# A change to a kernel

A Trainium2 kernel in raw Bass. Each change is traced through the code before it is run; then its result is given, and at the end why.

## The inputs

The reference program's inputs, by name, type and shape:

~~~text
x: float32 [64, 128, 512]
ctx_2048: float32 [64, 128, 512]
L0_attn_Wq: float32 [512, 512]
L0_attn_bq: float32 [512]
L0_attn_Wk: float32 [512, 512]
L0_attn_bk: float32 [512]
L0_attn_Wv: float32 [512, 512]
L0_attn_bv: float32 [512]
L0_attn_Wo: float32 [512, 512]
L0_attn_bo: float32 [512]
L0_xattn_Wi: float32 [1536, 16]
L0_xattn_bi: float32 [16]
L0_xattn_Wf: float32 [1536, 16]
L0_xattn_bf: float32 [16]
L0_xattn_ln_scale: float32 [512]
L0_ffn_select_weight: float32 [8, 512, 8]
L0_ffn_select_mean_diff: float32 [8, 512]
L0_ffn_imp_center: float32 [8]
L0_ffn_imp_slope: float32 [8]
L0_ffn_lora_update: float32 [8, 512, 8]
L0_ffn_lora_degen: float32 [8, 512, 8]
L0_ffn_bias_w: float32 [8, 512]
L0_ffn_debias_w: float32 [8, 512]
~~~

## The kernel

This version passes the check below. Parts that the changes do not touch are left out, as marked.

~~~python
from collections import namedtuple
from contextlib import ExitStack
import concourse.bass as bass
from concourse import mybir
ALU = mybir.AluOpType
ACT = mybir.ActivationFunctionType
AX_X = mybir.AxisListType.X
F32 = mybir.dt.float32
F32R = mybir.dt.float32r
BF16 = mybir.dt.bfloat16
P = 128
NT = 64
E = 512
CH = E // P
H = 16
D = E // H
# ... lines 17 to 23 stand in the diff
NW = 2 * NX * NR + NX
NL = NX * NR + NX
# ... lines 26 to 34 stand in the diff
    def older(self, n):
        return Tile(self.k - n, self.regs, self.dma, self.u)
    def parity(self):
        return self.k % 2
    def real(self):
        return self.regs is not None or 0 <= self.k < NT
    def index(self):
        return self.k if self.u is None else self.u * 2 + self.k
def upto(tile, back=0):
    if tile.regs is None:
        return min(max(tile.k + 1 - back, 0), NT)
    return tile.regs[tile.k + 1 - back]
# ... lines 47 to 56 left out
def bass_decoder(nc, x, ctx, wq, wk, wv, wo, bqkv, bo, rope, ident, mask_l, mask_r, head_rows,
                 w_gate, b_gate, ln_scale, w_expert, debias, degen, expert_rows, out):
    with ExitStack() as stack:
        def sb(name, shape, dt=F32):
            return stack.enter_context(nc.sbuf_tensor(name, shape, dt))
        def sem(name):
            return stack.enter_context(nc.semaphore(name))
        w_high = [sb(f"w{n}_high", [P, CH, E], F32R) for n in "qkvo"]
        w_low = [sb(f"w{n}_low", [P, CH, E], F32R) for n in "qkvo"]
        bias3 = sb("bias3", [P, 3 * E], BF16)
        bias_mid = sb("bias_mid", [1, 3 * E], BF16)
        ones_bf = sb("ones_bf", [P, P], BF16)
        ones_f = sb("ones_f", [P, P])
# ... lines 70 to 80 stand in the diff
        wx_prod = sb("wx_prod", [P, CH, NW])
        wx_shift = sb("wx_shift", [P, NW])
        degen_sb = sb("degen_sb", [NL, E])
        xrow_sb = sb("xrow_sb", [P, 3, NX])
        half_neg = sb("half_neg", [P, H])
        xb = [sb(f"xb{i}", [P, E]) for i in range(2)]
        xr = [sb(f"xr{i}", [P, E]) for i in range(2)]
        x_high = sb("x_high", [P, CH, P], F32R)
        x_low = sb("x_low", [P, CH, P], F32R)
        QT = sb("QT", [P, E])
        KT = sb("KT", [P, E])
        VT = sb("VT", [P, E])
        VG = sb("VG", [P, CH, P])
# ... lines 94 to 98 left out
        O_high = sb("O_high", [P, E], F32R)
        O_low = sb("O_low", [P, E], F32R)
        r1 = sb("r1", [P, E])
        st1 = sb("st1", [P, 6])
        mv1 = sb("mv1", [P, 2])
        ve1 = sb("ve1", [P, 1])
        rs1 = sb("rs1", [P, 1])
        x1 = [sb(f"x1_{i}", [P, E]) for i in range(2)]
        cb = [sb(f"cb{i}", [P, E]) for i in range(2)]
# ... lines 108 to 114 stand in the diff
        g_ln = sb("g_ln", [H, P])
# ... lines 116 to 122 stand in the diff
        HT = sb("HT", [P, CH, P])
        Hs = sb("Hs", [P, CH, TW])
        h_abs = sb("h_abs", [P, H])
        h_n1 = sb("h_n1", [P, H])
        h_n2 = sb("h_n2", [P, H])
        h_nn = sb("h_nn", [P, H])
        sq = sb("sq", [P, H, D])
        h_var = sb("h_var", [P, H])
        h_ve = sb("h_ve", [P, H])
# ... lines 132 to 137 left out
        x2 = [sb(f"x2_{i}", [P, E]) for i in range(2)]
# ... lines 139 to 159 left out
        y3 = [sb(f"y3_{i}", [P, E]) for i in range(2)]
# ... lines 161 to 163 left out
        rs3 = sb("rs3", [P, 1])
        nm3 = sb("nm3", [P, 1])
        yo = sb("yo", [P, E])
        quad = stack.enter_context(nc.psum_tensor("quad", [P, 4, 512], F32))
        bank = {i: stack.enter_context(nc.psum_tensor(f"bank{i}", [P, 512], F32)) for i in range(4, 8)}
        once = """const_in w_in bias_step prod_set shift_ps scale_set
            shift_set pads_set high_set low_set center_set mean_set""".split()
# ... lines 171 to 177 stand in the diff
            x2T_ps x2T_sb F_ps fz_sb fz2_sb fn1_sb fn2_sb fn3_sb fs_sb fu_sb fv_sb fe_sb fe1_sb
            gate_sb gmax_sb gkey_sb gkmax_sb oh_sb L_sb LT_ps LT_sb Y_ps y3_sb st3_sb mv3_sb
            ve3_sb rs3_sb nm3_sb yo_sb""".split()
        four = "Dx_sb Dm_sb C_sb".split()
        two = "x_in c_in r_in mb_in".split()
        semaphores = {n: sem(n) for n in once + each + ["y_out", "m_out"]}
        semaphores |= {n: [sem(f"{n}{j}") for j in range(4)] for n in four}
        semaphores |= {n: [sem(f"{n}{j}") for j in range(2)] for n in two}
        s = namedtuple("Semaphores", semaphores)(**semaphores)
        w_in = [[Dx[0][:, i].rearrange("p c n -> p (c n)") for i in range(CH)],
                [Dx[1][:, i].rearrange("p c n -> p (c n)") for i in range(CH)],
                [Mb[0][:, 4 * c:4 * c + 4, :].rearrange("p g n -> p (g n)") for c in range(CH)],
                [Mb[1][:, 4 * c:4 * c + 4, :].rearrange("p g n -> p (g n)") for c in range(CH)]]
        bias_in = [t[0:1, :] for t in (y3[0], y3[1], yo)]
# ... lines 192 to 198 stand in the diff
        ]
        CONST_IN = 16 * len(consts)
        def flat(t):
            return t[:].rearrange("p w v n -> p (w v n)")
        def chunks(t):
            return t[:].rearrange("p c n -> p (c n)")
        def edge(eng, t, *pairs):
            if t.regs is None:
                for semaphore, back in pairs:
                    eng.wait_ge(semaphore, upto(t, back))
# ... lines 209 to 220 left out
        block = stack.enter_context(nc.Block())
        @block.sync
        def _(sp):
            sp.wait_ge(s.center_set, 1)
            for dst, src in consts:
                sp.dma_start(dst, src).then_inc(s.const_in, 16)
            def load_x(t):
                for w in range(4):
                    rows = xb[t.parity()][32 * w:32 * w + 32, :]
                    sp.dma_start(rows, x_v[t.index(), w]).then_inc(
                        s.x_in[t.parity()], 16)
            def load_res(t):
                sp.dma_start(xr[t.parity()][:], x[t.index()]).then_inc(s.r_in[t.parity()], 16)
            def load_ctx(t):
                sp.dma_start(cb[t.parity()][:], ctx[t.index()]).then_inc(s.c_in[t.parity()], 16)
            def store(t):
                sp.wait_ge(s.yo_sb, upto(t))
                sp.dma_start(out[t.index()], yo[:]).then_inc(s.y_out, 16)
            def spread_M(t):
                sp.wait_ge(s.M_sb, upto(t))
                edge(sp, t, (s.Dx_sb[3], 2))
                sp.dma_start(m_dram[t.parity()], M_row[:]).then_inc(s.m_out, 16)
                sp.wait_ge(s.m_out, stored(t.older(-1)))
                sp.dma_start(Mb[t.parity()][:], m_dram[t.parity()].unsqueeze(0).broadcast_to([P, H, P])).then_inc(
# ... lines 245 to 248 left out
            for n, w in enumerate((wq, wk, wv, wo)):
                for c in range(CH):
                    sp.dma_start(w_in[n][c], w[c * P:(c + 1) * P]).then_inc(s.w_in, 16)
            load_x(Tile(1))
            def step(a):
                n2, n1, c, f = a.older(-2), a.older(-1), a.older(1), a.older(6)
                if n2.real():
                    sp.wait_ge(s.xT_ps, upto(n2, 2))
                    load_x(n2)
                if n1.real():
                    sp.wait_ge(s.r1_sb, upto(n1, 2))
# ... lines 260 to 264 left out
                if n1.real():
                    sp.wait_ge(s.c1_sb, upto(n1, 2))
                    load_ctx(n1)
            steps(sp, step, NT - 2)
            sp.wait_ge(s.y_out, 16 * NT)
        @block.tensor
        def _(pe):
            mm = nc.tensor.matmul
            def transposes(dst, src):
                for c in range(CH):
                    last = nc.tensor.transpose(dst[:, c * P:(c + 1) * P], src[:, c * P:(c + 1) * P], id_sb[:])
                return last
            def bias(b, n):
                mm(bank[b][:], ones_bf[:], bias3[:, n * E:(n + 1) * E], start=True, stop=False)
            def product(b, high, low, n, first):
                for c in range(CH):
                    mm(bank[b][:], high[:, c, :], w_high[n][:, c, :], start=first and c == 0, stop=False)
                    mm(bank[b][:], high[:, c, :], w_low[n][:, c, :], start=False, stop=False)
                for c in range(CH):
                    last = mm(bank[b][:], low[:, c, :], w_high[n][:, c, :], start=False, stop=c == CH - 1)
                return last
            def p_xT(t):
# ... lines 287 to 292 stand in the diff
                if t.k == 0 and t.regs is None:
                    pe.wait_ge(s.low_set, 4)
                pe.wait_ge(s.xlow_sb, upto(t))
                edge(pe, t, (s.xhigh_sb, 0), (s.VT_sb, 1), (s.VG_sb, 1), (s.fn1_sb, 5))
                bias(4, 0)
                product(4, x_high, x_low, 0, False).then_inc(s.q_ps, 1)
            def p_k(t):
                pe.wait_ge(s.x2T_sb, upto(t, 4))
                edge(pe, t, (s.xhigh_sb, 0), (s.xlow_sb, 0), (s.Hs_sb, 3), (s.y3_sb, 6), (s.LT_sb, 6))
                bias(6, 1)
                product(6, x_high, x_low, 1, False).then_inc(s.k_ps, 1)
            def p_v(t):
                pe.wait_ge(s.fn1_sb, upto(t, 4))
                edge(pe, t, (s.xhigh_sb, 0), (s.xlow_sb, 0), (s.VG_sb, 1), (s.QT_sb, 0))
                bias(4, 2)
                product(4, x_high, x_low, 2, False).then_inc(s.v_ps, 1)
            def p_VG(t):
                pe.wait_ge(s.VT_sb, upto(t))
                edge(pe, t, (s.QT_sb, 0), (s.fn1_sb, 4))
                transposes(bank[4], VT).then_inc(s.VG_ps, 1)
            def a_S(t):
                for j in range(4):
# ... lines 315 to 321 stand in the diff
                        for w in range(4):
                            rows = slice(32 * w, 32 * w + 32)
                            last = mm(quad[32 * c:32 * c + 32, w, 32 * v:32 * v + 32], QT[rows, cols], KT[rows, cols],
                                      start=False, stop=True, skip_group_check=True, tile_position=(32 * w, 32 * c))
                last.then_inc(s.S_ps, 1)
            def a_O(t):
# ... lines 328 to 334 stand in the diff
                            rows = slice(32 * c, 32 * c + 32)
                            last = mm(quad[32 * w:32 * w + 32, c, 32 * v:32 * v + 32], VG[rows, v, 32 * w:32 * w + 32],
                                      PT[rows, w, v, :], start=True, stop=True, skip_group_check=True,
                                      tile_position=(32 * c, 32 * w))
                last.then_inc(s.O_ps, 1)
            def a_proj(t):
                pe.wait_ge(s.Olow_sb, upto(t))
                edge(pe, t, (s.Ohigh_sb, 0), (s.cT_sb, 0), (s.xlow_sb, -1), (s.x1T_sb, 1))
                high = O_high[:].rearrange("p (c n) -> p c n", n=P)
                low = O_low[:].rearrange("p (c n) -> p c n", n=P)
                product(5, high, low, 3, True).then_inc(s.proj_ps, 1)
            def m_cT(t):
                pe.wait_ge(s.c_in[t.parity()], landed(t, 1))
                edge(pe, t, (s.xlow_sb, 0), (s.r1_sb, 1), (s.x1T_sb, 1))
                transposes(bank[5], cb[t.parity()]).then_inc(s.cT_ps, 1)
            def m_x1T(t):
                pe.wait_ge(s.x1_sb, upto(t))
                edge(pe, t, (s.cT_sb, 0), (s.xlow_sb, -1), (s.r1_sb, 0))
                transposes(bank[5], x1[t.parity()]).then_inc(s.x1T_ps, 1)
            def m_gate(t):
# ... lines 355 to 370 stand in the diff
                edge(pe, t, (s.x1T_sb, 0), (s.cT_sb, 0), (s.sub_sb, -1), (s.Ohigh_sb, -1), (s.Olow_sb, -1))
                for n in range(CH):
                    for j in range(4):
                        rows = slice(32 * j, 32 * j + 32)
                        last = mm(quad[:, j, n * P:(n + 1) * P], cT[t.parity()][rows, n, :], x1T[t.parity()][rows, n, :],
                                  start=True, stop=True)
                last.then_inc(s.QK_ps, 1)
            def m_HT(t):
# ... lines 379 to 385 stand in the diff
                        last = mm(bank[7][32 * j:32 * j + 32, n * P:(n + 1) * P], c1[t.parity()][:, 4 * n + j, :],
                                  Dx[t.parity()][:, j, n, :], start=True, stop=True, skip_group_check=True,
                                  tile_position=(0, 32 * j))
# ... lines 389 to 399 stand in the diff
                edge(pe, t, (s.Hs_sb, -1), (s.y3_sb, 2), (s.KT_sb, -3), (s.LT_sb, 2))
                transposes(bank[6], x2[t.parity()]).then_inc(s.x2T_ps, 1)
            def x_F(t):
                pe.wait_ge(s.x2T_sb, upto(t))
                pe.wait_ge(s.QT_sb, upto(t, -4))
                edge(pe, t, (s.VT_sb, -3), (s.VG_sb, -3))
                for c in range(CH):
                    last = mm(bank[4][:, 0:NW], x2T[:, c, :], wx_sb[:, c, :], start=(c == 0), stop=(c == CH - 1))
                last.then_inc(s.F_ps, 1)
            def x_LT(t):
                pe.wait_ge(s.L_sb, upto(t))
                pe.wait_ge(s.KT_sb, upto(t, -5))
# ... lines 412 to 419 stand in the diff
            pe.wait_ge(s.pads_set, PADS)
            for _ in range(WARM):
                mm(bank[5][:, 0:P], ones_bf[:], ones_bf[:], start=True, stop=True)
            for c in range(CH):
                last = mm(bank[4][:, 0:NW], ones_f[:], wx_prod[:, c, :], start=(c == 0), stop=(c == CH - 1))
            last.then_inc(s.shift_ps, 1)
# ... lines 426 to 432 stand in the diff
                    m_gate(c)
                if b.real():
                    a_S(b)
# ... lines 436 to 439 left out
                if d.real():
                    m_H(d)
                if b.real():
# ... lines 443 to 460 stand in the diff
                    p_k(a)
                if c.real():
                    m_QK(c)
# ... lines 464 to 471 left out
        def _(act):
            go = nc.scalar.activation
            def p_xT(t):
                act.wait_ge(s.xT_ps, upto(t))
                edge(act, t, (s.q_ps, 1), (s.k_ps, 1), (s.v_ps, 1))
                go(chunks(x_high), bank[5][:], ACT.Copy).then_inc(s.xhigh_sb, 1)
            def p_VG(t):
                act.wait_ge(s.VG_ps, upto(t))
                edge(act, t, (s.O_ps, 1))
                go(chunks(VG), bank[4][:], ACT.Copy).then_inc(s.VG_sb, 1)
            def a_exp(t):
                act.wait_ge(s.sub_sb, upto(t))
                edge(act, t, (s.sum_sb, 1), (s.PT_sb, 1))
                go(flat(ex), flat(ex), ACT.Exp).then_inc(s.ex_sb, 1)
            def a_O(t):
                act.wait_ge(s.O_ps, upto(t))
                edge(act, t, (s.proj_ps, 1))
                go(O_high[:].rearrange("p (g c n) -> p c g n", c=4, n=2),
                   quad[:, :, 0:P].rearrange("p c (g n) -> p c g n", n=2), ACT.Copy).then_inc(s.Ohigh_sb, 1)
            def m_cT(t):
                act.wait_ge(s.cT_ps, upto(t))
                edge(act, t, (s.gate_ps, 2), (s.QK_ps, 2))
                go(chunks(cT[t.parity()]), bank[5][:], ACT.Copy).then_inc(s.cT_sb, 1)
            def m_HT(t):
                act.wait_ge(s.HT_ps, upto(t))
                edge(act, t, (s.H_ps, 1))
                go(chunks(HT), bank[7][:], ACT.Copy).then_inc(s.HT_sb, 1)
            def m_x1T(t):
                act.wait_ge(s.x1T_ps, upto(t))
                edge(act, t, (s.gate_ps, 2), (s.QK_ps, 2))
                go(chunks(x1T[t.parity()]), bank[5][:], ACT.Copy).then_inc(s.x1T_sb, 1)
# ... lines 503 to 511 stand in the diff
                edge(act, t, (s.Fs_sb, 1))
                go(g_neg[:], gs[32:GW, :], ACT.Relu, scale=-1.0)
                act.wait_ge(s.gexp_sb, upto(t))
                go(g_ln[:], g_exp[32:GW, :], ACT.Ln, bias=1.0).then_inc(s.gln_sb, 1)
# ... lines 516 to 522 stand in the diff
                    act.wait_ge(s.mb_in[t.parity()], landed(t, 1))
                    act.wait_ge(s.acol_sb, upto(t))
                    act.wait_ge(s.HT_ps, upto(t, 2))
                for n in range(CH):
                    h = 4 * n + j
                    last = go(Dx[t.parity()][:, j, n, :], Mb[t.parity()][:, h, :], ACT.Exp,
                              bias=a_col[t.parity()][:, h:h + 1], scale=-1.0)
                last.then_inc(s.Dx_sb[j], 1)
# ... lines 531 to 540 stand in the diff
                go(h_abs[:].rearrange("p (c j) -> p c j", j=4), Hs[:, :, P:TW], ACT.Abs).then_inc(s.habs_sb, 1)
            def r_sq(t):
                act.wait_ge(s.Hs_sb, upto(t))
                edge(act, t, (s.hvar_sb, 1))
                go(sq[:].rearrange("p (c j) d -> p c (j d)", j=4), Hs[:, :, 0:P], ACT.Square, scale=float(D) ** -0.5).then_inc(s.sq_sb, 1)
            def x_x2T(t):
                act.wait_ge(s.x2T_ps, upto(t))
                edge(act, t, (s.F_ps, 1))
                go(chunks(x2T), bank[6][:], ACT.Copy).then_inc(s.x2T_sb, 1)
            def x_exp(t):
                act.wait_ge(s.fv_sb, upto(t))
                edge(act, t, (s.fe1_sb, 1))
                go(f_e[:], f_v[:], ACT.Exp, scale=-1.0).then_inc(s.fe_sb, 1)
            def x_LT(t):
                act.wait_ge(s.LT_ps, upto(t))
                edge(act, t, (s.Y_ps, 1))
                go(LT[:], bank[6][0:NL, 0:P], ACT.Copy).then_inc(s.LT_sb, 1)
            def x_yo(t):
# ... lines 559 to 561 left out
                go(yo[:], y3[t.parity()][:], ACT.Identity, bias=nm3[:], scale=rs3[:]).then_inc(s.yo_sb, 1)
            nc.scalar.preload_act_table_set("natural_log_exp_and_others")
            act.wait_ge(s.const_in, CONST_IN)
            act.wait_ge(s.w_in, 16 * 4 * CH)
            act.wait_ge(s.scale_set, 1)
            for n in range(4):
                for c in range(CH):
                    last = go(w_high[n][:, c, :], w_in[n][c], ACT.Copy)
# ... lines 570 to 613 left out
        def _(pool):
            tt = nc.gpsimd.tensor_tensor
            def p_xres(t):
                pool.wait_ge(s.r_in[t.parity()], landed(t, 1))
                pool.wait_ge(s.r1_sb, upto(t, 2))
                tt(xr[t.parity()][:], xr[t.parity()][:], bo_sb[:], ALU.add).then_inc(s.xres_sb, 1)
            def a_scale(t):
                pool.wait_ge(s.rec_sb, upto(t))
                tt(ex[:], ex[:], w_rec[:].unsqueeze(3).broadcast_to([P, 4, 4, 32]), ALU.mult).then_inc(s.exn_sb, 1)
            def m_mask(t, j):
                pool.wait_ge(s.pads_set, PADS)
                pool.wait_ge(s.Dx_sb[j], upto(t))
                nc.gpsimd.affine_select(Dx[t.parity()][:, j], Dx[t.parity()][:, j], compare_op=ALU.is_ge, fill=0.0, base=0,
                                        pattern=[[0, CH], [1, P]],
                                        channel_multiplier=-1).then_inc(s.Dm_sb[j], 1)
            def m_c1(t):
                pool.wait_ge(s.acol_sb, upto(t))
# ... lines 631 to 637 stand in the diff
                edge(pool, t, (s.y1_sb, 1))
                tt(h_rs[:], h_ve[:], half_neg[:], ALU.pow).then_inc(s.hrs_sb, 1)
            def r_y2(t):
                pool.wait_ge(s.y1_sb, upto(t))
# ... lines 642 to 648 stand in the diff
                edge(pool, t, (used, 1))
                tt(rs[:], ve[:], half_neg[:, 0:1], ALU.pow).then_inc(rs_sem, 1)
            def r_nn(t):
                pool.wait_ge(s.pads_set, PADS)
                pool.wait_ge(s.hn1_sb, upto(t))
                nc.gpsimd.tensor_scalar(h_n2[:], h_n1[:], ML_EPS, 1e18, ALU.add, ALU.min).then_inc(s.hn2_sb, 1)
                pool.wait_ge(s.hn2_sb, upto(t))
                edge(pool, t, (s.hve_sb, 1))
                tt(h_nn[:], h_n2[:], h_n2[:], ALU.mult).then_inc(s.hnn_sb, 1)
            def x_score(t):
                pool.wait_ge(s.fn3_sb, upto(t))
                tt(f_s[:], f_sc[:], f_n3[:], ALU.mult).then_inc(s.fs_sb, 1)
                pool.wait_ge(s.fs_sb, upto(t))
                tt(f_u[:], f_s[:], xrow_sb[:, 0, :], ALU.subtract).then_inc(s.fu_sb, 1)
                pool.wait_ge(s.fu_sb, upto(t))
                edge(pool, t, (s.fe_sb, 1))
                tt(f_v[:], f_u[:], xrow_sb[:, 1, :], ALU.mult).then_inc(s.fv_sb, 1)
            def x_nm(t):
                edge(pool, t, (s.yo_sb, 1))
                pool.wait_ge(s.pads_set, PADS)
                pool.wait_ge(s.rs3_sb, upto(t))
                nc.gpsimd.tensor_scalar(nm3[:], mv3[:, 0:1], rs3[:], -1.0, ALU.mult, ALU.mult).then_inc(s.nm3_sb, 1)
            pool.wait_ge(s.const_in, CONST_IN)
            nc.gpsimd.memset(half_neg[:], -0.5).then_inc(s.pads_set, 1)
# ... lines 673 to 686 stand in the diff
                last = tt(w_low[3][:, c, :], w_in[3][c], w_high[3][:, c, :], ALU.subtract)
# ... lines 688 to 705 stand in the diff
                if e.real():
                    x_score(e)
                if c.real():
                    r_nn(c)
                    r_pow(c)
                if f.real():
                    rsqrt(f, ve3, rs3, s.ve3_sb, s.rs3_sb, s.yo_sb)
# ... lines 713 to 720 left out
        def _(dve):
            tt = nc.vector.tensor_tensor
            ts = nc.vector.tensor_scalar
# ... lines 724 to 762 left out
            def a_low(t):
                dve.wait_ge(s.Ohigh_sb, upto(t))
                edge(dve, t, (s.proj_ps, 1))
                tt(O_low[:].rearrange("p (g c n) -> p c g n", c=4, n=2),
                   quad[:, :, 0:P].rearrange("p c (g n) -> p c g n", n=2),
                   O_high[:].rearrange("p (g c n) -> p c g n", c=4, n=2), ALU.subtract).then_inc(s.Olow_sb, 1)
            def norm_stats(t, r, st, mv, ve, st_sem, mv_sem, ve_sem):
                edge(dve, t, (ve_sem, 1))
                nc.vector.bn_stats(st[:], r[:]).then_inc(st_sem, 1)
                dve.wait_ge(s.pads_set, PADS)
# ... lines 773 to 775 left out
                ts(ve[:], mv[:, 1:2], LN_EPS, None, ALU.add).then_inc(ve_sem, 1)
            def a_r1(t):
                dve.wait_ge(s.proj_ps, upto(t))
                dve.wait_ge(s.xres_sb, upto(t))
                tt(r1[:], bank[5][:], xr[t.parity()][:], ALU.add).then_inc(s.r1_sb, 1)
            def a_stats(t):
                dve.wait_ge(s.r1_sb, upto(t))
                edge(dve, t, (s.rs1_sb, 1))
                norm_stats(t, r1, st1, mv1, ve1, s.st1_sb, s.mv1_sb, s.ve1_sb)
            def a_x1(t):
# ... lines 786 to 791 stand in the diff
                                             ALU.add).then_inc(s.Fs_sb, 1)
                dve.wait_ge(s.Fs_sb, upto(t))
                tt(gs[0:H, :], gs[0:H, :], Fs[:], ALU.add).then_inc(s.a_sb, 1)
                dve.wait_ge(s.a_sb, upto(t))
                if t.regs is not None or t.k >= 1:
                    dve.wait_ge(s.m_out, stored(t))
                nc.vector.tensor_tensor_scan(M_row[:], gs[0:H, :], gs[0:H, :], -3.0e38, ALU.max,
                                             ALU.max).then_inc(s.M_sb, 1)
                dve.wait_ge(s.M_sb, upto(t))
                tt(gs[32:GW, :], M_row[:], Fs[:], ALU.subtract).then_inc(s.FM_sb, 1)
            def m_C(t, j):
                dve.wait_ge(s.QK_ps, upto(t))
                dve.wait_ge(s.Dm_sb[j], upto(t))
                stt(out=Dx[t.parity()][:, j], in0=quad[:, j, :].rearrange("p (c n) -> p c n", n=P),
                    scalar=float(D) ** -0.5, in1=Dx[t.parity()][:, j], op0=ALU.mult, op1=ALU.mult).then_inc(s.C_sb[j], 1)
            def r_norm(t):
# ... lines 808 to 810 left out
                tt(h_n1[:], h_abs[:], eFM[t.parity()][:], ALU.max).then_inc(s.hn1_sb, 1)
# ... lines 812 to 856 left out
            def x_gate(t):
# ... lines 858 to 864 left out
                stt(out=g_key[:], in0=gate[:], scalar=g_max[:], in1=xrow_sb[:, 2, :], op0=ALU.is_equal,
                    op1=ALU.mult).then_inc(s.gkey_sb, 1)
# ... lines 867 to 872 left out
                ts(L[:, nw:NL], g_key[:], g_kmax[:], g_max[:], ALU.is_equal, ALU.mult).then_inc(s.oh_sb, 1)
                dve.wait_ge(s.oh_sb, upto(t))
                tt(L[:, 0:nw].rearrange("p (n r) -> p n r", r=NR),
                   fz[:, nw:2 * nw].rearrange("p (n r) -> p n r", r=NR),
                   L[:, nw:NL].unsqueeze(2).broadcast_to([P, NX, NR]), ALU.mult).then_inc(s.L_sb, 1)
            def x_y3(t):
# ... lines 879 to 881 left out
                stt(out=y3[t.parity()][:], in0=x2[t.parity()][:], scalar=g_rest[t.parity()][:], in1=bank[6][:],
                    op0=ALU.mult, op1=ALU.add).then_inc(s.y3_sb, 1)
            def x_stats(t):
                dve.wait_ge(s.y3_sb, upto(t))
                edge(dve, t, (s.rs3_sb, 1))
                norm_stats(t, y3[t.parity()], st3, mv3, ve3, s.st3_sb, s.mv3_sb, s.ve3_sb)
            nc.vector.memset(bg_sb[:], 0.0).then_inc(s.center_set, 1)
            nc.vector.memset(bias3[:], 0.0)
            nc.vector.memset(ones_f[:], 1.0).then_inc(s.pads_set, 1)
            nc.vector.memset(ones_bf[:], 1.0).then_inc(s.pads_set, 1)
            nc.vector.memset(pair_l[:], 0.0).then_inc(s.center_set, 1)
# ... lines 893 to 903 stand in the diff
            dve.wait_ge(s.const_in, CONST_IN)
            dve.wait_ge(s.center_set, 12)
            nc.vector.tensor_copy(head_t[:, P:TW], id_sb[:, D - 1:P:D])
            tt(head_t[:, 0:P], head_t[:, 0:P], id_sb[:], ALU.add).then_inc(s.pads_set, 1)
            dve.wait_ge(s.w_in, 16 * 4 * CH)
            for c in range(CH):
                ts(w_in[0][c], w_in[0][c], float(D) ** -0.5, None, ALU.mult)
            ts(bias_in[0], bias_in[0], float(D) ** -0.5, None, ALU.mult).then_inc(s.scale_set, 1)
            dve.wait_ge(s.scale_set, 1)
            for n in range(3):
                cols = slice(n * E, (n + 1) * E)
                nc.vector.tensor_copy(bias3[0:1, cols], bias_in[n]).then_inc(s.bias_step, 1)
                dve.wait_ge(s.bias_step, 5 * n + 1)
                tt(bias_rest[n], bias_in[n], bias3[0:1, cols], ALU.subtract).then_inc(s.bias_step, 1)
                dve.wait_ge(s.bias_step, 5 * n + 2)
                nc.vector.tensor_copy(bias_mid[:, cols], bias_rest[n]).then_inc(s.bias_step, 1)
                nc.vector.tensor_copy(bias3[32:33, cols], bias_rest[n]).then_inc(s.bias_step, 1)
                dve.wait_ge(s.bias_step, 5 * n + 3)
                tt(bias3[64:65, cols], bias_rest[n], bias_mid[:, cols], ALU.subtract).then_inc(s.bias_step, 1)
            for c in range(CH):
                middle = wx_sb[:, c, 2 * nw:NW]
                tt(wx_prod[:, c, 0:nw].rearrange("p (n r) -> p n r", r=NR),
                   wx_sb[:, c, 0:nw].rearrange("p (n r) -> p n r", r=NR),
                   middle.unsqueeze(2).broadcast_to([P, NX, NR]), ALU.mult)
                last = tt(wx_prod[:, c, nw:2 * nw].rearrange("p (n r) -> p n r", r=NR),
                          wx_sb[:, c, nw:2 * nw].rearrange("p (n r) -> p n r", r=NR),
                          debias_sb[:, c, :].unsqueeze(2).broadcast_to([P, NX, NR]), ALU.mult)
            last.then_inc(s.prod_set, 1)
            tt(wx_prod[:, :, 2 * nw:NW], wx_sb[:, :, 2 * nw:NW], wx_sb[:, :, 2 * nw:NW],
               ALU.mult).then_inc(s.prod_set, 2)
            dve.wait_ge(s.shift_ps, 1)
            nc.vector.tensor_copy(wx_shift[:], bank[4][:, 0:NW]).then_inc(s.shift_set, 1)
            dve.wait_ge(s.shift_set, 1)
            for n in range(3):
                dve.wait_ge(s.high_set, n + 1)
                for c in range(CH):
                    last = tt(w_low[n][:, c, :], w_in[n][c], w_high[n][:, c, :], ALU.subtract)
                last.then_inc(s.low_set, 1)
            def step(a):
                b, c, d, e, f, g = [a.older(n) for n in range(1, 7)]
                if b.real():
                    a_max(b)
                    a_sub(b)
                if f.real():
# ... lines 948 to 979 left out
                    p_KT(a)
                if c.real():
                    for j in (1, 3, 0, 2):
# ... lines 983 to 988 stand in the diff
                    m_scan(b)
            steps(dve, step)
def kernel(**inputs):
# ... lines 992 to 996 left out
    pair = np.arange(E).reshape(H, D // 2, 2).transpose(0, 2, 1).reshape(E)
# ... lines 998 to 1015 left out
    def gate_rows(a_i, a_f):
        rows = np.zeros((GW, a_i.shape[1]), a_i.dtype)
# ... lines 1018 to 1047 left out
~~~

## The check

Each version is built for the chip and then run in the instruction-level simulator with its race detector on. The run must end, and the outputs must be finite and agree with the reference within bounds. A version can fail by a data race, a semaphore race, a deadlock, NaN or inf, wrong values, a read of memory that it has not written, or a refusal by the build. The simulator fills memory that was never written with NaN and refuses most reads of bytes that still belong to an earlier tile.

## Change 1, to the kernel above

~~~diff
--- before.py
+++ after.py
@@ -17,7 +17,6 @@
 HD = D + 1
 G = 16
 GW = 32 + H
-GM = 64 + H
 TW = P + 4
 NX = 8
 NR = 8
@@ -26,9 +25,9 @@
 LN_EPS = 1e-5
 ML_EPS = 1e-6
 LAGS = 6
-PADS = 6
+PADS = 5
 PEEL = 10
-WARM = 26
+WARM = 27
 class Tile:
     def __init__(self, k, regs=None, dma=None, u=None):
         self.k, self.regs, self.dma, self.u = k, regs, dma, u
@@ -70,11 +69,11 @@
         bo_sb = sb("bo_sb", [P, E])
         id_sb = sb("id_sb", [P, P])
         head_t = sb("head_t", [P, TW])
-        pair_l = sb("pair_l", [33, P], BF16)
-        pair_r = sb("pair_r", [33, P], BF16)
-        wg_sb = sb("wg_sb", [P, 3, CH, GM])
-        wg_ctx = sb("wg_ctx", [P, CH, GM])
-        bg_sb = sb("bg_sb", [GM, 1])
+        pair_l = sb("pair_l", [P, P], BF16)
+        pair_r = sb("pair_r", [P, P], BF16)
+        wg_sb = sb("wg_sb", [P, 3, CH, GW])
+        wg_ctx = sb("wg_ctx", [P, CH, GW])
+        bg_sb = sb("bg_sb", [GW, 1])
         lns_sb = sb("lns_sb", [P, E])
         wx_sb = sb("wx_sb", [P, CH, NW])
         debias_sb = sb("debias_sb", [P, CH, NX])
@@ -108,7 +107,7 @@
         c1 = [sb(f"c1_{i}", [P, H, D]) for i in range(2)]
         x1T = [sb(f"x1T{i}", [P, CH, P]) for i in range(2)]
         cT = [sb(f"cT{i}", [P, CH, P]) for i in range(2)]
-        gs = sb("gs", [GM, P])
+        gs = sb("gs", [GW, P])
         g_abs = sb("g_abs", [GW, P])
         g_neg = sb("g_neg", [H, P])
         g_exp = sb("g_exp", [GW, P])
@@ -116,7 +115,7 @@
         Fs = sb("Fs", [H, P])
         M_row = sb("M_row", [H, P])
         Mb = [sb(f"Mb{i}", [P, H, P]) for i in range(2)]
-        a_col = [sb(f"a_col{i}", [P, GM]) for i in range(2)]
+        a_col = [sb(f"a_col{i}", [P, GW]) for i in range(2)]
         eFM = [sb(f"eFM{i}", [P, H]) for i in range(2)]
         Dx = [sb(f"Dx{i}", [P, 4, CH, P]) for i in range(2)]
         m_dram = nc.dram_tensor("m_rows", (2, H, P), F32, kind="Internal").ap()
@@ -171,7 +170,7 @@
         each = """xT_ps xhigh_sb xlow_sb q_ps k_ps v_ps QT_sb KT_sb VT_sb VG_ps VG_sb xres_sb
             S_ps max_sb sub_sb ex_sb sum_sb rec_sb exn_sb PT_sb
             O_ps Ohigh_sb Olow_sb proj_ps r1_sb st1_sb mv1_sb ve1_sb rs1_sb x1_sb
-            x1T_ps x1T_sb cT_ps cT_sb c1_sb gate_ps gs_sb gabs_sb gexp_sb gln_sb
+            x1T_ps x1T_sb cT_ps cT_sb c1_sb gate_ps gs_sb gsum_sb gabs_sb gexp_sb gln_sb
             Fs_sb a_sb M_sb FM_sb aT_ps acol_sb QK_ps HT_ps HT_sb H_ps Hs_sb sq_sb
             habs_sb hn1_sb hn2_sb hnn_sb hvar_sb hve_sb hrs_sb y1_sb y2_sb r2_sb
             st2_sb mv2_sb ve2_sb rs2_sb x2_sb rs2sq_sb
@@ -192,7 +191,7 @@
         bias_rest = [t[0:1, :] for t in (x1[0], x1[1], x2[0])]
         consts = [
             *[(bias_in[n], bqkv[:, n * E:(n + 1) * E]) for n in range(3)], (bo_sb[:], bo.broadcast_to([P, E])), (id_sb[:], ident),
-            (wg_sb[:, :, :, 0:GW], w_gate.rearrange("(m c p) n -> p m c n", p=P, c=CH)), (bg_sb[0:GW], b_gate),
+            (wg_sb[:], w_gate.rearrange("(m c p) n -> p m c n", p=P, c=CH)), (bg_sb[:], b_gate),
             (lns_sb[:], ln_scale.broadcast_to([P, E])), (wx_sb[:], w_expert.rearrange("(c p) n -> p c n", p=P)),
             (debias_sb[:], debias.rearrange("(c p) n -> p c n", p=P)), (degen_sb[:], degen),
             (xrow_sb[:], expert_rows.unsqueeze(0).broadcast_to([P, 3, NX])),
@@ -287,6 +286,7 @@
                 pe.wait_ge(s.x_in[t.parity()], landed(t, 4))
                 if t.regs is not None or t.k >= 1:
                     pe.wait_ge(s.cT_sb, upto(t, 1))
+                    pe.wait_ge(s.Hs_sb, upto(t, 4))
                 edge(pe, t, (s.r1_sb, 2), (s.x1T_sb, 2))
                 transposes(bank[5], xb[t.parity()]).then_inc(s.xT_ps, 1)
             def p_q(t):
@@ -315,7 +315,8 @@
                     pe.wait_ge(s.C_sb[j], upto(t, 2))
                 edge(pe, t, (s.QT_sb, 0), (s.KT_sb, 0), (s.Ohigh_sb, 1), (s.Olow_sb, 1))
                 for w in range(4):
-                    mm(quad[:, w, 0:P], pair_l[:], pair_r[:], start=True, stop=True, skip_group_check=True)
+                    rows = slice(32 * w, 32 * w + 32)
+                    mm(quad[:, w, 0:P], pair_l[rows, :], pair_r[rows, :], start=True, stop=True, skip_group_check=True)
                 for v in range(4):
                     for c in range(4):
                         cols = slice(v * P + 32 * c, v * P + 32 * c + 32)
@@ -328,7 +329,7 @@
                 pe.wait_ge(s.pads_set, PADS)
                 pe.wait_ge(s.PT_sb, upto(t))
                 pe.wait_ge(s.VG_sb, upto(t))
-                edge(pe, t, (s.sub_sb, 0), *[(s.C_sb[j], 2) for j in range(4)])
+                edge(pe, t, (s.Hs_sb, 3), (s.sub_sb, 0), *[(s.C_sb[j], 2) for j in range(4)])
                 for v in range(4):
                     for w in range(4):
                         for c in range(4):
@@ -355,16 +356,17 @@
                 pe.wait_ge(s.x1T_sb, upto(t))
                 edge(pe, t, (s.cT_sb, 0), (s.acol_sb, 1), (s.Hs_sb, 2))
                 for n in range(CH):
-                    mm(bank[7][0:GM, 0:P], wg_sb[:, 0, n, :], x1T[t.parity()][:, n, :], start=(n == 0), stop=False)
-                for n in range(CH):
-                    last = mm(bank[7][0:GM, 0:P], wg_ctx[:, n, :], cT[t.parity()][:, n, :], start=False,
-                              stop=(n == CH - 1))
+                    mm(bank[7][0:GW, 0:P], wg_sb[:, 0, n, :], x1T[t.parity()][:, n, :], start=(n == 0),
+                       stop=(n == CH - 1), skip_group_check=True, tile_position=(0, 0))
+                    last = mm(bank[7][64:64 + GW, 0:P], wg_ctx[:, n, :], cT[t.parity()][:, n, :], start=(n == 0),
+                              stop=(n == CH - 1), skip_group_check=True, tile_position=(0, 64))
                 last.then_inc(s.gate_ps, 1)
             def m_aT(t):
+                pe.wait_ge(s.pads_set, PADS)
                 pe.wait_ge(s.FM_sb, upto(t))
-                pe.wait_ge(s.Hs_sb, upto(t, 1))
-                edge(pe, t, (s.gs_sb, 0), (s.a_sb, 0), (s.HT_sb, 1))
-                nc.tensor.transpose(bank[7][:, 0:GM], gs[:], id_sb[0:GM, 0:GM]).then_inc(s.aT_ps, 1)
+                pe.wait_ge(s.HT_sb, upto(t, 1))
+                edge(pe, t, (s.gsum_sb, 0), (s.a_sb, 0), (s.HT_sb, 1))
+                nc.tensor.transpose(bank[7][:, 0:GW], gs[:], id_sb[0:GW, 0:GW]).then_inc(s.aT_ps, 1)
             def m_QK(t):
                 for j in range(3):
                     pe.wait_ge(s.Dm_sb[j], upto(t))
@@ -379,7 +381,7 @@
                 pe.wait_ge(s.c1_sb, upto(t))
                 for j in range(4):
                     pe.wait_ge(s.C_sb[j], upto(t))
-                pe.wait_ge(s.gs_sb, upto(t, -1))
+                pe.wait_ge(s.gsum_sb, upto(t, -1))
                 edge(pe, t, (s.Hs_sb, 1), (s.acol_sb, 0))
                 for n in range(CH):
                     for j in range(4):
@@ -389,11 +391,10 @@
                 last.then_inc(s.HT_ps, 1)
             def m_H(t):
                 pe.wait_ge(s.HT_sb, upto(t))
-                pe.wait_ge(s.LT_sb, upto(t, 3))
-                edge(pe, t, (s.y3_sb, 4), (s.x2T_sb, 2), (s.KT_sb, -2))
+                pe.wait_ge(s.sub_sb, upto(t, -2))
+                edge(pe, t, (s.Hs_sb, 1))
                 for n in range(CH):
-                    last = mm(bank[6 + n // 2][:, (n % 2) * TW:(n % 2 + 1) * TW], HT[:, n, :], head_t[:],
-                              start=True, stop=True)
+                    last = mm(quad[:, n, P:P + TW], HT[:, n, :], head_t[:], start=True, stop=True, skip_group_check=True)
                 last.then_inc(s.H_ps, 1)
             def x_x2T(t):
                 pe.wait_ge(s.x2_sb, upto(t))
@@ -412,8 +413,8 @@
                 edge(pe, t, (s.Hs_sb, -2), (s.y3_sb, 1), (s.x2T_sb, -1))
                 nc.tensor.transpose(bank[6][0:NL, 0:P], L[:], id_sb[:]).then_inc(s.LT_ps, 1)
             def x_Y(t):
-                pe.wait_ge(s.Hs_sb, upto(t, -3))
-                edge(pe, t, (s.LT_sb, 0), (s.x2T_sb, -1), (s.KT_sb, -5))
+                pe.wait_ge(s.LT_sb, upto(t))
+                edge(pe, t, (s.x2T_sb, -1), (s.KT_sb, -5))
                 mm(bank[6][:], LT[:], degen_sb[:], start=True, stop=True).then_inc(s.Y_ps, 1)
             pe.wait_ge(s.const_in, CONST_IN)
             pe.wait_ge(s.prod_set, 3)
@@ -426,7 +427,8 @@
             pe.wait_ge(s.shift_set, 1)
             pe.wait_ge(s.bias_step, 15)
             pe.wait_ge(s.center_set, 12)
-            pe.wait_ge(s.mean_set, 6)
+            pe.wait_ge(s.mean_set, 5)
+            pe.wait_ge(s.high_set, 4)
             def step(a):
                 b, c, d, e, f, g = [a.older(n) for n in range(1, 7)]
                 if c.real():
@@ -443,18 +445,18 @@
                     m_cT(b)
                 if c.real():
                     m_aT(c)
-                if b.real():
-                    p_VG(b)
                 if g.real():
                     x_Y(g)
+                if b.real():
+                    p_VG(b)
                 if a.real():
                     p_xT(a)
                 if b.real():
                     a_O(b)
+                if a.real():
+                    p_q(a)
                 if e.real():
                     x_x2T(e)
-                if a.real():
-                    p_q(a)
                 if b.real():
                     a_proj(b)
                 if a.real():
@@ -503,9 +505,9 @@
             def m_gs(t):
                 act.wait_ge(s.gate_ps, upto(t))
                 edge(act, t, (s.aT_ps, 1))
-                go(gs[:], bank[7][0:GM, 0:P], ACT.Identity, bias=bg_sb[:]).then_inc(s.gs_sb, 1)
+                go(gs[:], bank[7][0:GW, 0:P], ACT.Identity, bias=bg_sb[:]).then_inc(s.gs_sb, 1)
             def m_softplus(t):
-                act.wait_ge(s.gs_sb, upto(t))
+                act.wait_ge(s.gsum_sb, upto(t))
                 go(g_abs[32:GW, :], gs[32:GW, :], ACT.Abs).then_inc(s.gabs_sb, 1)
                 act.wait_ge(s.gabs_sb, upto(t))
                 go(g_exp[32:GW, :], g_abs[32:GW, :], ACT.Exp, scale=-1.0).then_inc(s.gexp_sb, 1)
@@ -516,7 +518,7 @@
             def m_acol(t):
                 act.wait_ge(s.aT_ps, upto(t))
                 edge(act, t, (s.hn1_sb, 2), (s.c1_sb, 2))
-                go(a_col[t.parity()][:], bank[7][:, 0:GM], ACT.Copy)
+                go(a_col[t.parity()][:], bank[7][:, 0:GW], ACT.Copy)
                 go(eFM[t.parity()][:], bank[7][:, 32:32 + H], ACT.Exp, scale=-1.0).then_inc(s.acol_sb, 1)
             def m_Dx(t, j):
                 if j == 2:
@@ -531,10 +533,7 @@
             def m_Hs(t):
                 act.wait_ge(s.H_ps, upto(t))
                 edge(act, t, (s.hn1_sb, 1), (s.y1_sb, 1))
-                for m in range(2):
-                    last = go(Hs[:, 2 * m:2 * m + 2, :], bank[6 + m][:, 0:2 * TW].rearrange("p (c n) -> p c n", n=TW),
-                              ACT.Copy)
-                last.then_inc(s.Hs_sb, 1)
+                go(Hs[:], quad[:, :, P:P + TW], ACT.Copy).then_inc(s.Hs_sb, 1)
             def r_abs(t):
                 act.wait_ge(s.Hs_sb, upto(t))
                 edge(act, t, (s.hn1_sb, 1))
@@ -631,7 +630,7 @@
                 pool.wait_ge(s.c_in[t.parity()], landed(t, 1))
                 pool.wait_ge(s.HT_ps, upto(t, 2))
                 tt(c1[t.parity()][:, :, 0:D - 1], cb[t.parity()][:].rearrange("p (h d) -> p h d", d=D)[:, :, 0:D - 1],
-                   a_col[t.parity()][:, 64:GM].unsqueeze(2).broadcast_to([P, H, D - 1]),
+                   a_col[t.parity()][:, 16:16 + H].unsqueeze(2).broadcast_to([P, H, D - 1]),
                    ALU.subtract).then_inc(s.c1_sb, 1)
             def r_pow(t):
                 pool.wait_ge(s.hve_sb, upto(t))
@@ -642,7 +641,7 @@
                 tt(r2[:], r2[:], lns_sb[:], ALU.mult).then_inc(s.y2_sb, 1)
             def r_r2(t):
                 pool.wait_ge(s.y2_sb, upto(t))
-                edge(pool, t, (s.x1_sb, 0))
+                pool.wait_ge(s.x1_sb, upto(t, -1))
                 tt(r2[:], r2[:], x1[t.parity()][:], ALU.add).then_inc(s.r2_sb, 1)
             def rsqrt(t, ve, rs, ve_sem, rs_sem, used):
                 pool.wait_ge(ve_sem, upto(t))
@@ -673,14 +672,12 @@
             for i in range(2):
                 last = nc.gpsimd.memset(c1[i][:], 1.0)
             last.then_inc(s.pads_set, 1)
-            nc.gpsimd.memset(wg_sb[:, 0, :, GW:GM], 0.0).then_inc(s.mean_set, 1)
-            nc.gpsimd.memset(wg_ctx[:, :, GW:GM], 0.0).then_inc(s.mean_set, 1)
+            tt(wg_ctx[:], wg_sb[:, 1], wg_sb[:, 2], ALU.add).then_inc(s.mean_set, 1)
             for j in range(4):
-                pool.wait_ge(s.mean_set, 2 + j)
-                place = wg_ctx[32 * j:32 * j + 32].rearrange("p c n -> p (c n)")[:, 64 + j:CH * GM:GM + 4]
+                pool.wait_ge(s.mean_set, 1 + j)
+                place = wg_ctx[32 * j:32 * j + 32].rearrange("p c n -> p (c n)")[:, 16 + j:CH * GW:GW + 4]
                 nc.gpsimd.memset(place, 1.0 / D).then_inc(s.mean_set, 1)
-            pool.wait_ge(s.mean_set, 6)
-            tt(wg_ctx[:, :, 0:GW], wg_sb[:, 1, :, 0:GW], wg_sb[:, 2, :, 0:GW], ALU.add).then_inc(s.pads_set, 1)
+            pool.wait_ge(s.mean_set, 5)
             pool.wait_ge(s.pads_set, PADS)
             pool.wait_ge(s.high_set, 4)
             for c in range(CH):
@@ -688,18 +685,17 @@
             last.then_inc(s.low_set, 1)
             def step(a):
                 b, c, d, e, f = [a.older(n) for n in range(1, 6)]
+                if d.real():
+                    r_r2(d)
+                if c.real():
+                    m_mask(c, 0)
+                    m_mask(c, 1)
+                if b.real():
+                    rsqrt(b, ve1, rs1, s.ve1_sb, s.rs1_sb, s.x1_sb)
+                if c.real():
+                    m_mask(c, 3)
                 if a.real():
                     p_xres(a)
-                if c.real():
-                    m_mask(c, 0)
-                    m_mask(c, 1)
-                if d.real():
-                    r_r2(d)
-                if b.real():
-                    rsqrt(b, ve1, rs1, s.ve1_sb, s.rs1_sb, s.x1_sb)
-                if c.real():
-                    m_mask(c, 3)
-                if a.real():
                     a_scale(a)
                 if d.real():
                     rsqrt(d, ve2, rs2, s.ve2_sb, s.rs2_sb, s.x2_sb)
@@ -786,6 +782,9 @@
                 dve.wait_ge(s.rs1_sb, upto(t))
                 edge(dve, t, (s.r2_sb, 2), (s.x1T_ps, 2))
                 ts(x1[t.parity()][:], r1[:], mv1[:, 0:1], rs1[:], ALU.subtract, ALU.mult).then_inc(s.x1_sb, 1)
+            def m_gsum(t):
+                dve.wait_ge(s.gs_sb, upto(t))
+                tt(gs[:], bank[7][64:64 + GW, 0:P], gs[:], ALU.add).then_inc(s.gsum_sb, 1)
             def m_scan(t):
                 dve.wait_ge(s.gln_sb, upto(t))
                 nc.vector.tensor_tensor_scan(Fs[:], g_neg[:], g_ln[:], 0.0, ALU.add,
@@ -893,11 +892,18 @@
             nc.vector.memset(pair_r[:], 0.0).then_inc(s.center_set, 1)
             nc.vector.memset(head_t[:], 0.0).then_inc(s.center_set, 1)
             dve.wait_ge(s.center_set, 4)
-            for n in range(2):
-                row = slice(32 * n, 32 * n + 1)
-                nc.vector.memset(pair_l[row, :].rearrange("p (g n) -> p g n", n=2)[:, :, n], 1.0).then_inc(s.center_set, 1)
-                last = nc.vector.memset(pair_r[row, :].rearrange("p (g n) -> p g n", n=2)[:, :, 1 - n], -1e30)
-                last.then_inc(s.center_set, 1)
+            def pairs(t, rows, n):
+                return t[rows, :].rearrange("p (g n) -> p g n", n=2)[:, :, n]
+            nc.vector.memset(pairs(pair_l, slice(0, P), 1), 1.0).then_inc(s.center_set, 1)
+            nc.vector.memset(pairs(pair_r, slice(0, P), 0), -1e30).then_inc(s.center_set, 1)
+            dve.wait_ge(s.center_set, 6)
+            for w in range(4):
+                row = slice(32 * w, 32 * w + 1)
+                nc.vector.memset(pairs(pair_l, row, 0), 1.0)
+                nc.vector.memset(pairs(pair_l, row, 1), 0.0)
+                nc.vector.memset(pairs(pair_r, row, 0), 0.0)
+                last = nc.vector.memset(pairs(pair_r, row, 1), -1e30)
+            last.then_inc(s.center_set, 2)
             for i in range(4):
                 column = 32 * i + D - 1
                 nc.vector.memset(head_t[32 * i:32 * i + 32, column:column + 1], -1.0).then_inc(s.center_set, 1)
@@ -983,6 +989,8 @@
                         m_C(c, j)
                 if e.real():
                     x_shift(e)
+                if b.real():
+                    m_gsum(b)
                 if d.real():
                     r_stats(d)
                 if b.real():
~~~

### Trace

1. The hunks, in order.
- Constants: GM goes; PADS 6→5; WARM 26→27.
- `pair_l`, `pair_r` become [128, P]; `wg_sb`, `wg_ctx`, `bg_sb`, `gs`, `a_col` shrink from GM=80 to GW=48.
- New semaphore `gsum_sb`; the const DMAs fill all of `wg_sb` and `bg_sb`.
- `p_xT` gains a wait on `Hs_sb`.
- `a_S` uses a 32-row mask product per bank; `a_O` gains an `Hs_sb` edge.
- `m_gate` writes two bank 7 groups; `m_aT`, `m_HT` waits change.
- `m_H` moves from banks 6/7 to quad columns 128..259; `x_Y` waits on `LT_sb`.
- PE prologue waits; PE order: Y before VG, q before x2T.
- ACT: `m_gs`, `m_softplus`, `m_acol`, `m_Hs`.
- Pool: `m_c1` columns, `r_r2` wait, wg_ctx setup, step order.
- DVE: new `m_gsum`, pair memsets, a `m_gsum(b)` call.

2. Setup counts. `pads_set`: ones_f, ones_bf, the head_t add, half_neg, c1 give 5 = PADS. `mean_set`: the add gives 1, four memsets make 5; the waits 1+j and the PE's 5 agree. `center_set`: bg, pair_l, pair_r, head_t give 4; two whole memsets give 6; the last row memset adds 2, making 8; four head_t columns give 12. All are reachable. The wait for 6 orders the row overwrites behind the whole-tile memsets.

3. Mean columns. The place slice is `16 + j:CH * GW:GW + 4`: start 16+j, stop 192, step 52, so 16+j, 68+j, 120+j, 172+j, four elements. In chunk c that is column 16+4c+j, head h=4c+j, rows 32j..32j+31, weight 1/32. `m_c1` reads `a_col[..., 16:16 + H]`, the same heads. Columns 16..31 must otherwise be zero; `gate_rows` starts with `np.zeros((GW, ...))`, its filling is left out, and a GW of 32+H leaves exactly that gap. The scan touches gs rows 0:16 and 32:48 only, so the means survive to the transpose.

4. Mask. Rows other than 32w have pair_l=1 on odd columns and pair_r=-1e30 on even ones: 31 rows sum to -3.1e31 at (odd, even). Row 32w gives -1e30 at (even, odd). Same-parity entries are 0. All finite, and exp gives 0. The operands are 32 rows at base 32w, as QK's `cT[...][rows, n, :]` already are. Bank w is written only by row tile 32w, both by the mask and by the S products that follow, so the row-tile collision in the Trainium skill's PSUM page does not arise. start=True sets the bits on which S accumulates.

5. Gate. Two interleaved groups write bank 7 at partitions 0..47 and 64..111. Does the second start=True clear the first? The PSUM page of the Trainium skill gives a zero region as bank × written quadrants: quadrants 0–1 against 2–3, disjoint. Column positions 0 and 64 match the outputs. K is 128 for both, so there is no row-tile conflict.

6. `m_gsum` reads bank 7 [64:112] and gs [0:48] on DVE: one PSUM input, one SBUF input, legal starts. ACT's read of that bank precedes it through `gs_sb`. Softplus waits for gsum, so no reader sees half a sum. HT(d) waits `upto(t, -1)` of gsum, tile c, before overwriting bank 7. aT(c) comes after FM(c), itself after gsum(c), and after `HT_sb` of d. The next gate follows QK of the previous tile, whose Dm waits imply Dx and acol. Bank 7 closes.

7. Does `m_gsum(b)` deadlock? In DVE step a it waits for gate(b), first on PE in step a+1. DVE work ahead of it is m_C(c) (QK(c), PE step a) and x_shift(e). `x_F(e)` waits QT(a), and p_v(a) waits fn1(e), so F lies between q(a) and v(a). The old aT(c) also required x_shift of f through FM(c), so F(f) was already before aT(c). HT(d) needs gsum(c), from DVE step a-1; printed lines show no cycle. PE lines 436–439 and 464–471 are left out.

8. H in quad, columns 128..259 of each 512. Before H(d): QK(d) was read by C(d), which HT(d) awaits; S(b) was read by sub(b), awaited through `upto(t, -2)` = d+2 = b. O(c) was read before proj(c). sub(b) is early in DVE step a and does not need H(d), so the wait is reachable. At the tail, `min(..., NT)` caps it.

9. After H(d): O(b) writes the same four banks at columns 0..127. Can it collide with ACT's `m_Hs(d)`? With a=20, b=19, d=17. The new edge `(s.Hs_sb, 3)` covers at most tile 16, and p_xT's wait `upto(t, 4)` covers tile 16; neither covers 17. A remaining candidate is `pe.wait_ge(s.VG_sb, upto(t))`, tile 19. In the old PE order aT(18) waited Hs(17) and preceded VG(19); an ACT order with VG(19) ahead of Hs(17) would then have blocked for ever. The old version passes and the ACT step order is outside the diff, so Hs(17) precedes VG(19) on ACT. The Trainium skill's TensorE page makes ACT strict FIFO, and VG(19) waits for a PE transpose issued after H(17). The VG wait therefore closes O(b) against Hs(d), and QK(c) later with it.

10. Bank 6. H no longer uses it. Y(g) now waits `LT_sb` directly, replacing H's old LT wait; the matmul operand LT is thus written. `H_ps` stays after LT on ACT as before. x2T(e) moves later on PE, which weakens nothing. ACT's order of x2T against xhigh(a) is left out: q(a) needs xlow(a), so an ACT order with x2T first would hang. The PE had xT ahead of x2T already; no printed line shows that inversion.

11. Bank 4: q(a) now precedes x2T(e), but `a_O(b)` before it already waits VG(b), so the VG data has been read. k(a) still waits x2T(e).

12. Pool order. r_r2(d) waits x1 of d+1=c, whose rs1 was issued one Pool step earlier. y2(d) likely also belongs to an earlier step, since r_pow(d) is in the preceding step's tail. r_r2(d) still precedes rsqrt(b), which x1(b) needs before reusing the parity buffer. xres(a) after mask(c,·) and rsqrt(b) depends on none of tile a's r1. No cycle.

13. Hs: one ACT read of [128, 4, 132] across four banks has the same form as O_high's read. All 132 columns per bank were written by H.

14. Ranking: no certain fault was found. The riskiest access is O(b) writing quad beside Hs(d)'s read, closed by `pe.wait_ge(s.VG_sb, upto(t))` with ACT's FIFO order. What is left is hang risk from the unseen ACT and PE order. The forecast is a pass.

Verdict before the run: it passes the check (chance of passing: 77 in 100).

### Result

The version passed the check. It also gave the right result on a Trainium2 chip.

## Why change 1 passed

A near version failed with a data race:

~~~text
RaceCondition: Single-core race (core 0)
WRITE(x1_1) without proper synchronization with prior op READ(x1_1) which is Pool instruction #167, but this WRITE is only synchronized with Pool instructions through #166.
Prior Instruction I-6029 :  PL TensorTensor wait:S[y2_sb]>=R[Pool_tmp_6026] out=[dt.float32@r2_set:[[512, 128], [1, 512]]] in=[dt.float32@r2_set:[[512, 128], [1, 512]], dt.float32@x1_1_set:[[512, 128], [1, 512]]] op=AluOpType.add  update:S[r2_sb]++1
[cut]
~~~

From that version to this one (the hunks that bear on the fault; 13 others are left out):

~~~diff
--- before.py
+++ after.py
@@ -649,5 +642,5 @@
             def r_r2(t):
                 pool.wait_ge(s.y2_sb, upto(t))
-                edge(pool, t, (s.x1_sb, 0))
+                pool.wait_ge(s.x1_sb, upto(t, -1))
                 tt(r2[:], r2[:], x1[t.parity()][:], ALU.add).then_inc(s.r2_sb, 1)
             def rsqrt(t, ve, rs, ve_sem, rs_sem, used):
@@ -691,19 +684,17 @@
                 last = tt(w_low[3][:, c, :], w_in[3][c], w_high[3][:, c, :], ALU.subtract)
             last.then_inc(s.low_set, 1)
-            pool.wait_ge(s.bo_set, 1)
             def step(a):
                 b, c, d, e, f = [a.older(n) for n in range(1, 6)]
+                if d.real():
+                    r_r2(d)
+                if c.real():
+                    m_mask(c, 0)
+                    m_mask(c, 1)
+                if b.real():
+                    rsqrt(b, ve1, rs1, s.ve1_sb, s.rs1_sb, s.x1_sb)
+                if c.real():
+                    m_mask(c, 3)
                 if a.real():
                     p_xres(a)
-                if c.real():
-                    m_mask(c, 0)
-                    m_mask(c, 1)
-                if b.real():
-                    rsqrt(b, ve1, rs1, s.ve1_sb, s.rs1_sb, s.x1_sb)
-                if d.real():
-                    r_r2(d)
-                if c.real():
-                    m_mask(c, 3)
-                if a.real():
                     a_scale(a)
                 if d.real():
~~~

The delicate place is the double buffer `x1`. The DVE write in `a_x1` of tile b reuses the buffer that Pool's `r_r2` of tile d, two tiles older, reads. Its direct guard is `edge(dve, t, (s.r2_sb, 2), (s.x1T_ps, 2))`. The printed `edge` emits waits only under `if t.regs is None:`. The wait always printed is on `rs1_sb`, which Pool raises in `rsqrt(b, ve1, rs1, ...)`. It covers the read only if `r_r2(d)` stands ahead of that rsqrt in Pool's queue.

Here `r_r2(d)` opens the Pool step, so it does. In the near version it followed `rsqrt(b, ...)` directly. The message says that the write was synchronized "only" through Pool #166 while the read was #167; #166 is likely that rsqrt, and the write is likely `a_x1`, which the message does not name.

The earlier read also gets `pool.wait_ge(s.x1_sb, upto(t, -1))` on every trip, where an `edge` stood. The kernel before this change had `r_r2(d)` ahead of the rsqrt too, which protected the same lines. The deciding rule comes from code and message: a semaphore raised by a compute instruction covers that engine's compute instructions up to the one that raises it, not later ones.

The trace in hindsight. Step 12 decided it: "r_r2(d) still precedes rsqrt(b), which x1(b) needs before reusing the parity buffer" is the order that the near version broke, though the final step ranked the `quad` access in step 9 as riskier.

Recounted: five `pads_set` increments, twelve for `center_set`, mean columns 16+4c+j, and quad columns 128 to 259 hold.

Steps 7, 9 and 10 rested partly on the left-out ACT and PE order; step 12 placed `r_y2` without its printed call. The passing run settles the open hang doubts in steps 7 and 10 for the build and simulator, and the chip gave the right result as well.

To carry over. When Pool work is reordered around a double buffer, check that each last read of the old tile still precedes the instruction whose semaphore admits the next write, above all where the direct wait sits in a helper that may emit nothing inside the loop.
